# A change to a kernel

A Trainium2 kernel in raw Bass. Each change is traced through the code before it is run; then its result is given, and at the end why.

## The inputs

From the reference program:

~~~python
kernel_name = 'mk_conv_preact_d2_conv_nhwc192_r2_d35baf'
~~~

The reference program's inputs, by name, type and shape:

~~~text
x: float32 [2, 128, 128, 96]
L0_conv_w_qkv: float32 [1, 1, 96, 288]
L0_conv_b_qkv: float32 [288]
L0_conv_w_dw: float32 [3, 3, 1, 288]
L0_conv_b_dw: float32 [288]
L0_conv_temperature: float32 [1, 4, 1, 1]
L0_conv_w_out: float32 [1, 1, 96, 96]
L0_conv_b_out: float32 [96]
~~~

## The kernel

This version passes the check below. Parts that the changes do not touch are left out, as marked.

~~~python
from contextlib import ExitStack
import concourse.bass as bass
from concourse import mybir
ALU = mybir.AluOpType
ACT = mybir.ActivationFunctionType
X = mybir.AxisListType.X
F32 = mybir.dt.float32
F16 = mybir.dt.float16
BF16 = mybir.dt.bfloat16
I32 = mybir.dt.int32
U32 = mybir.dt.uint32
P = 128
B, H, W, C = 2, 128, 128, 96
HEADS = 4
HC = C // HEADS
CV = C + 1
GN = 32
GC = C // GN
TAPS = [(dy, dx) for dy in range(3) for dx in range(3)]
WSCALE = 1024.0
PLANE = W * C
MG = 16
MC = 8
KK = 9
MR = MC * KK
HM, WM = W - 2, C - 2
ROUND = 1.5 * 2.0 ** 23
BIG = 1.0e30
TWO_ONES = 0x3C003C00
PADW = W + 2
XCR = C + 6
QROWS = 32
NQ = H // QROWS
def by_planes(d):
    return d.rearrange("y (x c) -> x y c", c=C)
class Count:
    def __init__(self, eng, sem):
        self.eng, self.sem, self.n = eng, sem, 0
    def done(self, ins):
        self.n += 1
        ins.then_inc(self.sem, 1)
        return self.n
    def then_wait(self, ins):
        self.eng.wait_ge(self.sem, self.done(ins))
def chunk_stats(nc, img, row, stats, q, groups):
    for g in groups:
        last = nc.vector.bn_stats(stats[:, g, bass.ds(q, 1), :].rearrange("p a s -> p (a s)"),
                                  img[:, bass.ds(row, QROWS), GC * g:GC * g + GC])
    return last
# ... lines 50 to 62 left out
def group_stats(nc, dve, c, stats, dev, part, ps, mom, ready, summed, rooted):
# ... lines 64 to 73 left out
    c.then_wait(nc.vector.reciprocal(mom[:, 1, :], mom[:, 1, :]))
def group_stats_sums(nc, pe, k, part, ps, ready, summed):
    for step, line in ((0, 3), (1, 1)):
        pe.wait_ge(ready, step + 1)
        nc.tensor.matmul(ps[:, step, :], k["mean_ones"][:, :], part[:, line, :], start=True,
                         stop=True).then_inc(summed, 1)
def group_stats_root(nc, act, k, ps, mom, summed, rooted):
    act.wait_ge(summed, 2)
    nc.scalar.activation(mom[:, 1, :], ps[:, 1, :], ACT.Sqrt, bias=k["eps"][:, 0:1]).then_inc(rooted, 1)
STACKS = 13
def stack_weights(eng, hi, lo, wa, wb, wc, sem):
    def move(dst, src):
        eng.dma_start(dst, src).then_inc(sem, 16)
# ... lines 87 to 95 left out
def load_image(eng, x_image, img, loaded, chunks=range(NQ)):
    for q in chunks:
        rows = slice(QROWS * q, QROWS * q + QROWS)
        eng.dma_start(img[:, rows, :], x_image.rearrange("y x c -> x y c")[:, rows, :]).then_inc(loaded[q], 16)
def prepare(nc, k, ins, x, img, img_in):
    with ExitStack() as ctx:
        sb = lambda n, s, d: ctx.enter_context(nc.sbuf_tensor(n, s, d))
        sem = lambda n: ctx.enter_context(nc.semaphore(n))
# ... lines 104 to 111 left out
        ps_wv = ctx.enter_context(nc.psum_tensor("ps_wv", [C, 2, 512], F32))
# ... lines 113 to 118 left out
        def _(sp):
            sp.dma_start(w_aug[0:C, :], ins["w_qkv"].rearrange("a b c o -> (a b c) o")).then_inc(weights_in, 16)
            sp.dma_start(w_aug[C:CV, :], ins["b_qkv"].rearrange("(a o) -> a o", a=1)).then_inc(weights_in, 16)
            sp.dma_start(dw_all[:].rearrange("p t o -> p (t o)"),
                         ins["w_dw"].rearrange("a b c o -> c (a b o)").to_broadcast([CV, KK * 3 * C])
                         ).then_inc(weights_in, 16)
            sp.dma_start(b_dw[C:CV, :], ins["b_dw"].rearrange("(a o) -> a o", a=1)).then_inc(weights_in, 16)
            sp.dma_start(k["w_out"][:, :], ins["w_out"].rearrange("a b c o -> (a b c) o")).then_inc(weights_in, 16)
            sp.dma_start(k["b_out"][C:CV, :], ins["b_out"].rearrange("(a o) -> a o", a=1)).then_inc(weights_in, 16)
            for h in range(HEADS):
                sp.dma_start(k["temp"][HC * h:HC * h + HC, :],
                             ins["temperature"].rearrange("a h b c -> (a b c) h")[:, h:h + 1]
                             .to_broadcast([HC, 1])).then_inc(weights_in, 16)
            load_image(sp, x[0], img, img_in, range(NQ // 2))
            sp.wait_ge(split, 1)
            stack_weights(sp, wqk_hi, wqk_lo, k["wa"], k["wb"], k["wc"], stacked)
            load_image(sp, x[0], img, img_in, range(NQ // 2, NQ))
            sp.wait_ge(stacked, 16 * STACKS)
        @block.gpsimd
        def _(pool):
            nc.gpsimd.memset(k["ident"][:, :], 0.0)
            nc.gpsimd.memset(k["same_head"][:, :], 0.0)
            nc.gpsimd.memset(k["order"][:, :], 0.0)
            nc.gpsimd.memset(k["same_block"][:, :], 1.0)
            nc.gpsimd.memset(k["group_planes"][:, :], 1.0)
            nc.gpsimd.memset(k["mean_ones"][:, :], 1.0 / P)
            nc.gpsimd.memset(k["zeros"][:, :], 0.0)
            nc.gpsimd.memset(k["eps"][:, :], 1e-5)
            nc.gpsimd.memset(k["plus_round"][:, :], ROUND)
            nc.gpsimd.memset(k["minus_round"][:, :], -ROUND)
            nc.gpsimd.iota(plane_i[:, :], [[0, 1]], base=0, channel_multiplier=1)
            nc.gpsimd.iota(iota_i[:, :], [[1, 32]], base=0, channel_multiplier=0).then_inc(zeroed, 1)
            pool.wait_ge(zeroed, 1)
            nc.gpsimd.affine_select(k["ident"][:, :], k["ident"][:, :], [[-1, P]], ALU.not_equal, 1.0,
                                    base=0, channel_multiplier=1)
            nc.gpsimd.affine_select(k["order"][:, :], k["order"][:, :], [[-1, MC], [-MC, 3], [-3 * MC, 3]],
                                    ALU.not_equal, 1.0, base=0, channel_multiplier=1)
            nc.gpsimd.affine_select(k["same_head"][:, :], k["same_head"][:, :], [[-HC, HEADS], [0, HC]],
                                    ALU.is_ge, -BIG, base=0, channel_multiplier=1)
            nc.gpsimd.affine_select(k["same_block"][:, :], k["same_block"][:, :], [[-MC, KK], [0, MC]],
                                    ALU.is_ge, 0.0, base=0, channel_multiplier=1)
            nc.gpsimd.affine_select(k["group_planes"][:, :], k["group_planes"][:, :], [[1, P]],
                                    ALU.is_ge, 0.0, base=0, channel_multiplier=-MC).then_inc(zeroed, 1)
            pool.wait_ge(zeroed, 2)
            nc.gpsimd.affine_select(k["group_planes"][:, :], k["group_planes"][:, :], [[-1, P]],
                                    ALU.is_ge, 0.0, base=MC - 1, channel_multiplier=MC)
            nc.gpsimd.affine_select(k["same_head"][:, :], k["same_head"][:, :], [[HC, HEADS], [0, HC]],
                                    ALU.is_ge, -BIG, base=HC - 1, channel_multiplier=-1)
            nc.gpsimd.affine_select(k["same_block"][:, :], k["same_block"][:, :], [[MC, KK], [0, MC]],
                                    ALU.is_ge, 0.0, base=MC - 1, channel_multiplier=-1).then_inc(pooled, 1)
        @block.vector
        def _(dve):
            c = Count(dve, dve_own)
            dve.wait_ge(pooled, 1)
            nc.vector.tensor_scalar(k["minus_ident"][:, :], k["ident"][:, :], -1.0, None, ALU.mult)
            nc.vector.tensor_copy(k["iota"][:, :], iota_i[:, :])
            nc.vector.tensor_copy(k["group_base"][:, :], plane_i[:, :])
            nc.vector.tensor_reduce(k["own"][:, :], k["ident"][0:MR, 0:MR].rearrange("p (j d) -> p d j", d=MC), X,
                                    ALU.add)
            c.then_wait(nc.vector.tensor_scalar(plane_i[:, :], plane_i[:, :], MC - 1, None, ALU.bitwise_and))
            plane_f = k["plane_f"]
            c.then_wait(nc.vector.tensor_copy(plane_f[:, :], plane_i[:, :]))
            nc.vector.tensor_scalar(k["group_base"][:, :], k["group_base"][:, :], plane_f[:, :], float(PLANE),
                                    ALU.subtract, ALU.mult)
            for half_ in range(2):
                nc.vector.tensor_scalar(k["own_block"][:, half_, :], k["iota"][:, 0:KK], -float(half_),
                                        plane_f[:, :], ALU.add, ALU.is_equal)
            for s in range(KK):
                last = nc.vector.tensor_scalar(k["second_block"][:, s:s + 1], plane_f[:, :], float(MC - s), None,
                                               ALU.is_ge)
            c.then_wait(last)
            nc.vector.tensor_scalar(k["first_part"][:, :], k["second_block"][:, :], -1.0, 1.0, ALU.mult, ALU.add)
            dve.wait_ge(weights_in, 16 * 10)
            c.then_wait(nc.vector.tensor_tensor(w_full[:], dw_all[:],
                                                w_aug[:].unsqueeze(1).to_broadcast([CV, KK, 3 * C]), ALU.mult))
            c.then_wait(nc.vector.tensor_tensor(w_full[C:CV, 4, :], w_full[C:CV, 4, :], b_dw[C:CV, :], ALU.add))
            dve.sem_inc(made, 1)
            dve.wait_ge(rounded, 1)
            nc.vector.scalar_tensor_tensor(wqk_lo[:], w_full[:, :, 0:2 * C], WSCALE, wqk_hi[:], ALU.mult,
                                           ALU.subtract).then_inc(split, 1)
            dve.wait_ge(turned, 1)
            nc.vector.tensor_copy(k["wv_t"][:, 0:5, :], ps_wv[:, 0, 0:5 * CV].rearrange("p (t c) -> p t c", c=CV))
            c.then_wait(nc.vector.tensor_copy(k["wv_t"][:, 5:9, :],
                                              ps_wv[:, 1, 0:4 * CV].rearrange("p (t c) -> p t c", c=CV)))
        @block.scalar
        def _(act):
            act.wait_ge(made, 1)
            nc.scalar.activation(wqk_hi[:], w_full[:, :, 0:2 * C], ACT.Copy, scale=WSCALE).then_inc(rounded, 1)
        @block.tensor
        def _(pe):
            pe.wait_ge(pooled, 1)
            pe.wait_ge(made, 1)
            for t in range(KK):
                last = nc.tensor.transpose(ps_wv[:, t // 5, (t % 5) * CV:(t % 5) * CV + CV],
                                           w_full[:, t, 2 * C:3 * C], k["ident"][0:CV, 0:CV])
            last.then_inc(turned, 1)
ATT_SEMS = ("stat_ready", "stat_summed", "stat_rooted", "a_dve", "padded", "ones_made", "ones_in", "turned",
            "normed", "hi_done", "lo_done", "mom_row", "mom_col", "conv_done", "qk_hi", "qk_lo", "gram_done",
            "gram_out", "att", "att_pe", "att_act", "wf_split", "wf_in", "outs", "evac") \
    + tuple(f"img_in{q}" for q in range(NQ)) + ("rows_ready0", "rows_ready1", "parts_in0", "parts_in1")
def attention(nc, b, k, x, img, x1_dram, x1_out, sems):
    UNITS = H // 4
    PAIRS = H // 2
    MOVES = 6
    with ExitStack() as ctx:
        sb = lambda n, s, d: ctx.enter_context(nc.sbuf_tensor(f"{n}{b}", s, d))
        psum = lambda n, s: ctx.enter_context(nc.psum_tensor(f"{n}{b}", s, F32))
# ... lines 226 to 229 left out
        low = sb("low", [C, 2, 4, PADW], F16)
        part = sb("part", [P, 4, GN], F32)
        mom = sb("mom", [P, 2, GN], F32)
        mom_c = sb("mom_c", [1, 2, C], F32)
        mom_t = sb("mom_t", [C, 2], F32)
        qk = sb("qk", [P, 2, 2, 4 * C], F16)
        gram = sb("gram", [C, 7 * C], F32)
        sc = sb("sc", [C, C], F32)
        sq = sb("sq", [C, 2, C], F32)
        small = sb("small", [C, 12], F32)
        probs = sb("probs", [C, C], F32)
        mix = sb("mix", [C, C], F32)
        wf = sb("wf", [CV, KK, C], F32)
        wf_hi = sb("wf_hi", [CV, KK, C], F16)
        wf_lo = sb("wf_lo", [CV, KK, C], F16)
        wfa, wfb = sb("wfa", [P, KK, C], F16), sb("wfb", [P, KK, C], F16)
        wfc = sb("wfc", [XCR, 3, C], F16)
        ps = [psum(f"ps_a{j}_", [P, 512]) for j in range(2)]
        ps_g = [psum(f"ps_g{j}_", [P, 512]) for j in range(2)]
        ps_s = psum("ps_s", [P, 2, GN])
        ps_w = psum("ps_w", [P, 2, 512])
        (stat_ready, stat_summed, stat_rooted, dve_own, padded, ones_made, ones_in, turned, normed, hi_done, lo_done,
         mom_row, mom_col, conv_done, qk_hi, qk_lo, gram_done, gram_out, att, att_pe, att_act, wf_split, wf_in,
         outs, evac) = (
            sems[n] for n in ATT_SEMS[:25])
        img_in = [sems[f"img_in{q}"] for q in range(NQ)]
        rows_ready = [sems[f"rows_ready{j}"] for j in range(2)]
        parts_in = [sems[f"parts_in{j}"] for j in range(2)]
        xcol = x[b].rearrange("y x c -> x y c")
        flat = lambda t: t.rearrange("p y x -> p (y x)")
        block = ctx.enter_context(nc.Block())
        @block.sync
        def _(sp):
            def load_rows(u, s, first=False):
                if b > 0:
                    if not first:
                        sp.wait_ge(turned, u - 1)
                    sp.dma_start(img[:, bass.ds(u * 4, 4), :], xcol[:, bass.ds(u * 4, 4), :]
                                 ).then_inc(rows_ready[s], 16)
            def spread(u, s):
                sp.wait_ge(lo_done, u + 1)
                rows = bass.ds(u * (4 * PADW) + PADW, 4 * PADW)
                lo = lambda c, d: low[32 * c:32 * c + 32, s].rearrange("p y x -> p (y x)")[:, d:4 * PADW]
                sp.dma_start(flat(xb[0:C])[:, rows], flat(xa[0:C])[:, rows]).then_inc(parts_in[s], 16)
                sp.dma_start(flat(xa[C:P])[:, rows], lo(0, 0)).then_inc(parts_in[s], 16)
                sp.dma_start(flat(xb[C:P])[:, rows], lo(1, 0)).then_inc(parts_in[s], 16)
                for dx in range(3):
                    sp.dma_start(flat(xc[32 * dx:32 * dx + 32])[:, bass.ds(u * (4 * PADW) + PADW, 4 * PADW - dx)],
                                 lo(2, dx)).then_inc(parts_in[s], 16)
            load_rows(0, 0, True)
            load_rows(1, 1, True)
            sp.wait_ge(ones_made, 3)
            for j in range(1, 6):
                sp.dma_start(flat(xc[C + j:C + j + 1])[:, 0:(H + 2) * PADW - 2],
                             flat(xc[C:C + 1])[:, j % 3:(H + 2) * PADW - 2 + j % 3]).then_inc(ones_in, 16)
            sp.wait_ge(padded, 1)
            with sp.Fori(0, UNITS // 2 - 1) as i:
                for s in range(2):
                    load_rows(i * 2 + (s + 2), s)
                    spread(i * 2 + s, s)
            for s in range(2):
                spread(UNITS - 2 + s, s)
            sp.wait_ge(wf_split, 1)
            stack_weights(sp, wf_hi, wf_lo, wfa, wfb, wfc, wf_in)
            for q in range(NQ):
                sp.wait_ge(evac, (q + 1) * (QROWS // 4))
                rows = slice(QROWS * q, QROWS * q + QROWS)
                sp.dma_start(by_planes(x1_dram)[:, rows, :], img[:, rows, :]).then_inc(x1_out, 16)
        @block.gpsimd
        def _(pool):
            nc.gpsimd.memset(low[:].rearrange("p s y x -> p (s y x)").bitcast(U32), 0).then_inc(ones_made, 1)
            pool.wait_ge(ones_made, 1)
            nc.gpsimd.memset(flat(xc[C:CV]).bitcast(U32), TWO_ONES).then_inc(ones_made, 1)
            pool.wait_ge(ones_made, 2)
            for border in (xc[C:CV, 0, :], xc[C:CV, H + 1, :], xc[C:CV, 1:H + 1, 0:1], xc[C:CV, 1:H + 1, W + 1:W + 2]):
                last = nc.gpsimd.memset(border, 0.0)
            last.then_inc(ones_made, 1)
            pool.wait_ge(ones_made, 3)
            for t, n in ((xa, P), (xb, P), (xc, C)):
                for row in (0, H + 1):
                    last = nc.gpsimd.memset(t[0:n, row, :], 0.0)
            for col in (0, W + 1):
                last = nc.gpsimd.memset(xa[0:C, 1:H + 1, col:col + 1], 0.0)
            last.then_inc(padded, 1)
        @block.vector
        def _(dve):
            c = Count(dve, dve_own)
            if b == 0:
                for q in range(NQ):
                    dve.wait_ge(img_in[q], 16)
# ... lines 320 to 324 left out
            dve.sem_inc(mom_row, 1)
            dve.wait_ge(mom_col, 1)
            c.then_wait(nc.vector.tensor_copy(mom_t[:, :], ps[0][0:C, 0:2]))
            dve.wait_ge(ones_made, 1)
            def norm(u, s, first=False):
                dve.wait_ge(turned, u + 1)
                if not first:
                    dve.wait_ge(hi_done, u - 1)
                    dve.wait_ge(lo_done, u - 1)
                nc.vector.tensor_scalar(z[:, s, :], ps_w[0:C, s, :], mom_t[:, 0:1], mom_t[:, 1:2], ALU.subtract,
                                        ALU.mult).then_inc(normed, 1)
            def low_part(u, s, first=False):
                dve.wait_ge(hi_done, u + 1)
                if not first:
                    dve.wait_ge(parts_in[s], (u - s) * (8 * MOVES))
                nc.vector.tensor_tensor(low[:, s, :, 1:W + 1], z[:, s, :].rearrange("p (y x) -> p y x", x=W),
                                        xa[0:C, bass.ds(u * 4 + 1, 4), 1:W + 1], ALU.subtract
                                        ).then_inc(lo_done, 1)
            def qk_low(u, s):
                dve.wait_ge(qk_hi, u + 1)
                nc.vector.tensor_tensor(qk[:, s, :, 2 * C:4 * C],
                                        ps[s][:, 0:4 * C].rearrange("p (r o) -> p r o", r=2),
                                        qk[:, s, :, 0:2 * C], ALU.subtract).then_inc(qk_lo, 1)
            norm(0, 0, True)
            norm(1, 1, True)
            low_part(0, 0, True)
# ... lines 351 to 355 left out
                    qk_low(i * 4 + 2 * s, 0)
                    qk_low(i * 4 + (2 * s + 1), 1)
            for u in range(PAIRS - 4, PAIRS):
                qk_low(u, u % 2)
            dve.wait_ge(gram_out, 1)
            g = lambda j: gram[:, j * C:j * C + C]
            nc.vector.tensor_tensor(sc[:, :], g(0), g(2), ALU.add)
            nc.vector.scalar_tensor_tensor(sq[:, 0, :], g(3), 2.0, g(1), ALU.mult, ALU.add)
            c.then_wait(nc.vector.scalar_tensor_tensor(sq[:, 1, :], g(6), 2.0, g(5), ALU.mult, ALU.add))
            c.then_wait(nc.vector.tensor_tensor(sc[:, :], sc[:, :], g(4), ALU.add))
            c.then_wait(nc.vector.tensor_tensor(sq[:], sq[:], k["ident"][0:C, 0:C].unsqueeze(1)
                                                .to_broadcast([C, 2, C]), ALU.mult))
            c.then_wait(nc.vector.tensor_reduce(small[:, 0:2], sq[:], X, ALU.add))
            dve.sem_inc(att, 1)
            dve.wait_ge(att_act, 1)
            c.then_wait(nc.vector.tensor_scalar(small[:, 2:4], small[:, 2:4], 1e-12 * WSCALE, None, ALU.max))
            c.then_wait(nc.vector.reciprocal(small[:, 4:6], small[:, 2:4]))
            nc.vector.tensor_scalar(sc[:, :], sc[:, :], small[:, 4:5], None, ALU.mult)
            c.then_wait(nc.vector.tensor_tensor(small[:, 6:7], small[:, 5:6], k["temp"][:, :], ALU.mult))
            dve.sem_inc(att, 1)
            dve.wait_ge(att_pe, 1)
            c.then_wait(nc.vector.scalar_tensor_tensor(sc[:, :], ps[0][0:C, 0:C], small[:, 6:7],
                                                       k["same_head"][:, :], ALU.mult, ALU.add))
            c.then_wait(nc.vector.tensor_reduce(small[:, 7:8], sc[:, :], X, ALU.max))
            c.then_wait(nc.vector.tensor_scalar(small[:, 8:9], small[:, 7:8], -1.0, None, ALU.mult))
            dve.sem_inc(att, 1)
            dve.wait_ge(att_act, 2)
            c.then_wait(nc.vector.reciprocal(small[:, 10:11], small[:, 9:10]))
            c.then_wait(nc.vector.tensor_scalar(probs[:, :], probs[:, :], small[:, 10:11], None, ALU.mult))
            dve.sem_inc(att, 1)
            dve.wait_ge(att_act, 4)
            c.then_wait(nc.vector.tensor_tensor(wf[C:CV, 4, :], wf[C:CV, 4, :], k["b_out"][C:CV, :], ALU.add))
            dve.sem_inc(att, 1)
            dve.wait_ge(att_act, 5)
            nc.vector.scalar_tensor_tensor(wf_lo[:], wf[:], WSCALE, wf_hi[:], ALU.mult, ALU.subtract
                                           ).then_inc(wf_split, 1)
            def add_rows(u, s):
                dve.wait_ge(outs, u + 1)
                rows = img[:, bass.ds(u * 4, 4), :]
                nc.vector.scalar_tensor_tensor(rows, ps[s][:, 0:4 * C].rearrange("p (y c) -> p y c", c=C),
                                               1.0 / WSCALE, rows, ALU.mult, ALU.add).then_inc(evac, 1)
            PER = QROWS // 4
            for j in range(PER):
                add_rows(j, j % 2)
            with dve.Fori(1, NQ) as q:
                dve.wait_ge(evac, q * PER)
                for j in range(PER):
                    add_rows(q * PER + j, j % 2)
                    chunk_stats(nc, img, q * QROWS - QROWS, k["stats"], q - 1,
                                range(GN // PER * j, GN // PER * (j + 1)))
            dve.wait_ge(evac, UNITS)
            c.then_wait(chunk_stats(nc, img, H - QROWS, k["stats"], NQ - 1, range(GN)))
        @block.scalar
        def _(act):
            group_stats_root(nc, act, k, ps_s, mom, stat_summed, stat_rooted)
            def high(u, s):
                act.wait_ge(normed, u + 1)
                nc.scalar.activation(xa[0:C, bass.ds(u * 4 + 1, 4), 1:W + 1],
                                     z[:, s, :].rearrange("p (y x) -> p y x", x=W), ACT.Copy).then_inc(hi_done, 1)
            def qk_high(u, s, first=False):
                act.wait_ge(conv_done, u + 1)
                if not first:
                    act.wait_ge(gram_done, u - 1)
                nc.scalar.activation(qk[:, s, :, 0:2 * C], ps[s][:, 0:4 * C].rearrange("p (r o) -> p r o", r=2),
                                     ACT.Copy).then_inc(qk_hi, 1)
            high(0, 0)
            high(1, 1)
            for s in range(2):
                high(s + 2, s)
                qk_high(2 * s, 0, s == 0)
                qk_high(2 * s + 1, 1, s == 0)
            with act.Fori(1, UNITS // 2 - 1) as i:
                for s in range(2):
                    high(i * 2 + (s + 2), s)
                    qk_high(i * 4 + 2 * s, 0)
                    qk_high(i * 4 + (2 * s + 1), 1)
            for u in range(PAIRS - 4, PAIRS):
                qk_high(u, u % 2)
            act.wait_ge(gram_done, PAIRS + 1)
            nc.scalar.activation(gram[:, 0:4 * C], ps_g[0][0:C, 0:4 * C], ACT.Copy)
            nc.scalar.activation(gram[:, 4 * C:7 * C], ps_g[1][0:C, 0:3 * C], ACT.Copy).then_inc(gram_out, 1)
            act.wait_ge(att, 1)
            nc.scalar.activation(small[:, 2:4], small[:, 0:2], ACT.Sqrt).then_inc(att_act, 1)
            act.wait_ge(att, 3)
            nc.scalar.activation(probs[:, :], sc[:, :], ACT.Exp, bias=small[:, 8:9],
                                 accum_out=small[:, 9:10]).then_inc(att_act, 1)
            act.wait_ge(att_pe, 2)
            nc.scalar.activation(mix[:, :], ps[1][0:C, 0:C], ACT.Copy).then_inc(att_act, 1)
            act.wait_ge(att_pe, 3)
            nc.scalar.activation(wf[:, 0:5, :], ps_w[0:CV, 0, 0:5 * C].rearrange("p (t o) -> p t o", o=C), ACT.Copy)
            nc.scalar.activation(wf[:, 5:9, :], ps_w[0:CV, 1, 0:4 * C].rearrange("p (t o) -> p t o", o=C),
                                 ACT.Copy).then_inc(att_act, 1)
            act.wait_ge(att, 5)
            nc.scalar.activation(wf_hi[:], wf[:], ACT.Copy, scale=WSCALE).then_inc(att_act, 1)
        @block.tensor
        def _(pe):
            def turn(u, s, first=False):
                if b > 0:
                    pe.wait_ge(rows_ready[s], (u - s) * 8 + 16)
                elif u % (QROWS // 4) == 0:
                    pe.wait_ge(img_in[u // (QROWS // 4)], 16)
                if not first:
                    pe.wait_ge(normed, u - 1)
                for r in range(4):
                    last = nc.tensor.transpose(ps_w[0:C, s, r * W:r * W + W], img[:, 4 * u + r, :], k["ident"][:, :])
                last.then_inc(turned, 1)
            def conv(bank, y, rows, wa, wb, wc, n, sem_):
                for r in range(rows):
                    out = bank[:, r * n:r * n + n]
                    for t, (dy, dx) in enumerate(TAPS):
                        row = y + r + dy
                        nc.tensor.matmul(out, xa[:, row, dx:dx + W], wa[:, t, :], start=(t == 0), stop=False)
                        nc.tensor.matmul(out, xb[:, row, dx:dx + W], wb[:, t, :], start=False, stop=False)
                    for dy in range(3):
                        last = nc.tensor.matmul(out, xc[:, y + r + dy, 0:W], wc[:, dy, :],
                                                start=False, stop=(dy == 2))
                last.then_inc(sem_, 1)
            def conv_qk(u, s, first=False):
                if not first:
                    pe.wait_ge(qk_lo, u - 1)
                conv(ps[s], u * 2, 2, k["wa"], k["wb"], k["wc"], 2 * C, conv_done)
            def grams(u, s):
                pe.wait_ge(qk_lo, u + 1)
                for r in range(2):
                    q = lambda j: qk[:, s, r, j * C:j * C + C]
                    mm = lambda out, a, c_: nc.tensor.matmul(out, a, c_, start=False, stop=False,
                                                             skip_group_check=True)
                    mm(ps_g[0][0:C, 0:4 * C], q(1), qk[:, s, r, :])
                    mm(ps_g[1][0:C, 0:C], q(3), q(0))
                    last = mm(ps_g[1][0:C, C:3 * C], q(0),
                              qk[:, s, r, :].rearrange("p (a o) -> p a o", a=2)[:, :, 0:C])
                last.then_inc(gram_done, 1)
            def rows_spread(u, s):
                pe.wait_ge(parts_in[s], (u - s) * (8 * MOVES) + 16 * MOVES)
            turn(0, 0, True)
            turn(1, 1, True)
            group_stats_sums(nc, pe, k, part, ps_s, stat_ready, stat_summed)
            pe.wait_ge(mom_row, 1)
            for j in range(2):
                last = nc.tensor.matmul(ps[0][0:C, j:j + 1], mom_c[0:1, j, :], k["ident"][0:1, 0:1], start=True,
                                        stop=True)
            last.then_inc(mom_col, 1)
            for bank in ps_g:
                nc.tensor.matmul(bank[0:C, 0:4 * C], k["zeros"][:, 0:C], k["zeros"][:, 0:4 * C], start=True,
                                 stop=False, skip_group_check=True)
            turn(2, 0)
            pe.wait_ge(padded, 1)
            pe.wait_ge(ones_in, 16 * 5)
            rows_spread(0, 0)
            conv_qk(0, 0, True)
            rows_spread(1, 1)
# ... lines 507 to 521 left out
                    grams(i * 4 + 2 * s, 0)
            rows_spread(UNITS - 1, 1)
            for u in range(PAIRS - 4, PAIRS):
                conv_qk(u, u % 2)
                grams(u - 1, (u - 1) % 2)
            grams(PAIRS - 1, 1)
            for bank in ps_g:
                last = nc.tensor.matmul(bank[0:C, 0:4 * C], k["zeros"][:, 0:C], k["zeros"][:, 0:4 * C],
                                        start=False, stop=True, skip_group_check=True)
            last.then_inc(gram_done, 1)
            pe.wait_ge(att, 2)
            nc.tensor.transpose(ps[0][0:C, 0:C], sc[:, :], k["ident"][0:C, 0:C]).then_inc(att_pe, 1)
            pe.wait_ge(att, 4)
            nc.tensor.matmul(ps[1][0:C, 0:C], probs[:, :], k["w_out"][:, :], start=True, stop=True
                             ).then_inc(att_pe, 1)
            pe.wait_ge(att_act, 3)
            for t in range(KK):
                last = nc.tensor.matmul(ps_w[0:CV, t // 5, (t % 5) * C:(t % 5) * C + C], k["wv_t"][:, t, :],
                                        mix[:, :], start=True, stop=True)
            last.then_inc(att_pe, 1)
            def conv_out(u, s, first=False):
                if not first:
                    pe.wait_ge(evac, u - 1)
                conv(ps[s], u * 4, 4, wfa, wfb, wfc, C, outs)
            pe.wait_ge(wf_in, 16 * STACKS)
            conv_out(0, 0, True)
            conv_out(1, 1, True)
            for u in range(2, UNITS):
                conv_out(u, u % 2)
def motif_grams(nc, b, k, img, f_dram, x1_out, att_sems):
    with ExitStack() as ctx:
        sb = lambda n, s, d: ctx.enter_context(nc.sbuf_tensor(f"{n}{b}", s, d))
        psum = lambda n, s: ctx.enter_context(nc.psum_tensor(f"{n}{b}", s, F32))
        sem = lambda n: ctx.enter_context(nc.semaphore(f"{n}{b}"))
# ... lines 556 to 573 left out
        both = sb("both", [P, 2, 3, KK], F32)
# ... lines 575 to 583 left out
        PER = 6
        PIECES = (MC, MC, 2 * MC, 4 * MC, 4 * MC, 4 * MC)
        starts = [sum(PIECES[:j]) for j in range(len(PIECES))]
        ON_DVE = 2
# ... lines 588 to 590 left out
        def _(sp):
            if b + 1 < B:
                for s_ in att_sems.values():
                    sp.sem_clear(s_)
            def load(g, s, first=False):
                if not first:
                    sp.wait_ge(lo_done, g - 1)
                for ki in range(3):
                    sp.dma_start(stage[s][0:HM, ki], f[ki:ki + HM, bass.ds(g * MC, MC), :]
                                 ).then_inc(stage_in[s], 16)
            for j in range(4):
                sp.wait_ge(f_done, min(j, 2) + 1)
                load(j, j % 2, j < 2)
            with sp.Fori(1, MG // 4) as q:
                sp.wait_ge(f_done, q + 3)
                for j in range(4):
                    load(q * 4 + j, j % 2)
            sp.wait_ge(x1_out, 16 * NQ)
            sp.wait_ge(f_out, 16 * MG)
        @block.gpsimd
        def _(pool):
            pool.wait_ge(f_done, ON_DVE)
            for j in range(ON_DVE, len(PIECES)):
                pool.wait_ge(sub_done, j + 1)
                fg = f[:, starts[j]:starts[j] + PIECES[j], :].rearrange("p y (g j) -> p y g j", j=GC)
                nc.gpsimd.tensor_tensor(fg, fg, mom[:, 1, :].unsqueeze(1).unsqueeze(3)
                                        .to_broadcast([P, PIECES[j], GN, GC]), ALU.mult).then_inc(f_done, 1)
        @block.scalar
        def _(act):
            group_stats_root(nc, act, k, ps_s, mom, summed, rooted)
            def high(i, s, first):
                act.wait_ge(stage_in[s], i * 48 + 48)
                if not first:
                    act.wait_ge(main_done, i * 2 + (s - 1))
                nc.scalar.activation(by_shift(patches[s], 0), stage[s][0:HM], ACT.Copy).then_inc(hi_done, 1)
            def halve(i, s, first):
                act.wait_ge(main_done, i * 2 + (s + 1))
                if not first:
                    act.wait_ge(a_done, i * 2 + (s - 1))
                nc.scalar.activation(half[:, s, :], ps_a[s][0:MR, 0:MR], ACT.Copy, scale=0.5).then_inc(half_done, 1)
            def store(g):
                planes = bass.ds(g * MC, MC)
                act.dma_start(by_planes(f_dram)[:, planes, :], f[:, planes, :]).then_inc(f_out, 16)
            for s in range(2):
                high(0, s, True)
                store(s)
            for s in range(2):
                halve(0, s, True)
                high(1, s, False)
                store(2 + s)
            with act.Fori(1, MG // 2 - 1) as i:
                for s in range(2):
                    halve(i, s, False)
                    high(i + 1, s, False)
                    store(i * 2 + (2 + s))
            for s in range(2):
                halve(MG // 2 - 1, s, False)
            for step, dst in enumerate((g_turn, g_all)):
                for j in range(3):
                    n = min(PER, MG - PER * j)
                    act.wait_ge(post_pe, 3 * step + j + 1)
                    nc.scalar.activation(dst[:, PER * j:PER * j + n, :],
                                         ps_t[j][0:MR, 0:n * MR].rearrange("p (g r) -> p g r", r=MR),
                                         ACT.Copy).then_inc(post_act, 1)
        @block.tensor
        def _(pe):
            group_stats_sums(nc, pe, k, part, ps_s, ready, summed)
            def grams(i, s, first):
                pe.wait_ge(lo_done, i * 2 + (s + 1))
                if not first:
                    pe.wait_ge(a_done, i * 2 + (s - 1))
                for w in range(WM):
                    cols = slice(3 * MC * w, 3 * MC * w + MR)
                    last = nc.tensor.matmul(ps_a[s][0:MR, 0:2 * MR], patches[s][0:HM, 0, cols],
                                            patches[s][0:HM, :, cols], start=(w == 0), stop=(w == WM - 1))
                last.then_inc(main_done, 1)
            grams(0, 0, True)
            grams(0, 1, True)
            with pe.Fori(1, MG // 2) as i:
                grams(i, 0, False)
                grams(i, 1, False)
            pe.wait_ge(a_done, MG)
            for g in range(MG):
                last = nc.tensor.matmul(ps_t[g // PER][0:MR, (g % PER) * MR:(g % PER) * MR + MR], g_half[:, g, :],
                                        k["order"][:, :], start=True, stop=True)
                if g % PER == PER - 1 or g == MG - 1:
                    last.then_inc(post_pe, 1)
            for g in range(MG):
                if g % PER == 0:
                    pe.wait_ge(post_act, g // PER + 1)
                out = ps_t[g // PER][0:MR, (g % PER) * MR:(g % PER) * MR + MR]
                nc.tensor.matmul(out, g_turn[:, g, :], k["order"][:, :], start=True, stop=False)
                last = nc.tensor.matmul(out, k["order"][:, :], g_turn[:, g, :], start=False, stop=True)
                if g % PER == PER - 1 or g == MG - 1:
                    last.then_inc(post_pe, 1)
            pe.wait_ge(pick_pe, 1)
            nc.tensor.matmul(ps_a[0][0:MR, 0:MG * MC], k["same_block"][:, :],
                             tmp[:].rearrange("p g d -> p (g d)"), start=True, stop=True).then_inc(post_pe, 1)
            pe.wait_ge(pick_pe, 2)
            nc.tensor.transpose(ps_a[1][0:MG, 0:MR], mn[:, :], k["ident"][0:MR, 0:MR]).then_inc(post_pe, 1)
            pe.wait_ge(picks, 1)
            nc.tensor.matmul(ps_s[:].rearrange("p a g -> p (a g)")[:, 0:3 * KK], k["group_planes"][:, :],
                             block_picks[:].rearrange("g v j -> g (v j)"), start=True, stop=True
                             ).then_inc(picks_spread, 1)
# ... lines 695 to 707 left out
            def low(i, s):
                dve.wait_ge(hi_done, i * 2 + (s + 1))
                nc.vector.tensor_tensor(by_shift(patches[s], 1), stage[s][0:HM], by_shift(patches[s], 0),
                                        ALU.subtract).then_inc(lo_done, 1)
# ... lines 712 to 779 left out
def motif_terms(nc, b, k, x, f_dram, x1_dram, out):
    R = 16
    N = H // R
    SLOTS = 4
    NR = R + 2
    BR = 4
    PRODS, RNDS = 4, 3
    with ExitStack() as ctx:
        sb = lambda n, s, d: ctx.enter_context(nc.sbuf_tensor(f"{n}{b}", s, d))
        sem = lambda n: ctx.enter_context(nc.semaphore(f"{n}{b}"))
# ... lines 790 to 802 left out
        scale = sb("scale", [P, KK], F32)
        index_f = sb("index_f", [P, 2, N], F32)
        index = sb("index", [P, 2, N], I32)
        acc = [ctx.enter_context(nc.psum_tensor(f"acc{s}_{b}", [P, R // BR, 512], F32)) for s in range(2)]
# ... lines 807 to 816 left out
        STATS_PER, STATS_AT, LOAD_AT = 13, 19, 6
        after = {i: number[(i, KK - 1)] + 1 for i in range(N)}
        first_row = lambda i: max(R * i - 2, 0)
        last_row = lambda i: min(R * i + R - 1, HM - 1)
        def product_made(eng, n):
            eng.wait_ge(prod_p if on_pool[n] else prod_v, sum(p == on_pool[n] for p in on_pool[:n + 1]))
# ... lines 823 to 839 left out
        def run(i):
            a = (first_row(i) - (R * i - 2)) * C
            return slice(a, a + (last_row(i) - first_row(i)) * C + WM)
# ... lines 843 to 845 left out
        def _(sp):
            def load_rows(dst, src, i, sem_):
                sp.dma_start(dst[:, i % SLOTS, :], src[:, R * i * C:(R * i + R) * C]).then_inc(sem_[i % SLOTS], 16)
            def load_next(q, piece):
                rows, slot = QROWS // 4, QROWS * (q % 2)
                if q >= 2 and piece == 0:
                    sp.wait_ge(next_stats, q - 1)
                sp.dma_start(x_next[:, slot + rows * piece:slot + rows * (piece + 1), :],
                             x[b + 1].rearrange("y x c -> x y c")[:, QROWS * q + rows * piece:
                                                                  QROWS * q + rows * (piece + 1), :]
                             ).then_inc(next_in[q % 2], 16)
            def store(i):
                sp.wait_ge(out_ready, i + 1)
                sp.dma_start(out_p[:, R * i * C:(R * i + R) * C], x1c[:, i % SLOTS, :]
                             ).then_inc(stored[i % SLOTS], 16)
            for i in range(2):
                load_rows(fc, f_dram, i, fc_in)
            for n, (i, sh) in enumerate(steps):
                if sh >= 1:
                    if sh == 1:
                        sp.wait_ge(near2_in[i % SLOTS], 16 * (i // SLOTS + 1))
                    product_made(sp, n - 2)
                    sp.dma_start(near[MC - sh:P:MC, i % SLOTS, run(i)], near2[MC - sh:P:MC, i % SLOTS, run(i)]
                                 ).then_inc(moved[i % 2], 16)
                if sh == 5 and i + 2 < N:
                    if i >= 2:
                        product_made(sp, number[(i - 2, KK - 1)])
                        product_made(sp, number[(i - 2, KK - 2)])
                        if b == 1:
                            sp.wait_ge(fold, i - 1)
                    load_rows(fc, f_dram, i + 2, fc_in)
                if i >= 2 and sh == 2:
                    store(i - 2)
                if sh == 1 and i < 2:
                    load_rows(x1c, x1_dram, i, x1_in)
                q, part = (n - LOAD_AT) // STATS_PER, (n - LOAD_AT) % STATS_PER
                if b + 1 < B and 0 <= q < NQ and part in (0, 3, 6, 9):
                    load_next(q, part // 3)
                if sh == 4 and i + 2 < N:
                    if i >= 2:
                        sp.wait_ge(stored[(i + 2) % SLOTS], 16 * ((i + 2) // SLOTS))
                    load_rows(x1c, x1_dram, i + 2, x1_in)
            for i in range(N - 2, N):
                store(i)
            for j in range(SLOTS):
                sp.wait_ge(stored[j], 16 * (N // SLOTS))
        @block.gpsimd
        def _(pool):
            def gather(i, second):
                s = i % SLOTS
                pool.indirect_dma_start(
                    (near2 if second else near)[:, s, run(i)], None, f_dram.rearrange("y (e o) -> (y e) o", o=1),
                    bass.IndirectOffsetOnAxis(ap=index[:, second, i:i + 1], axis=0)
                ).then_inc((near2_in if second else near_in)[s], 16)
            nc.gpsimd.memset(near[:, 0, 0:2 * C], 0.0).then_inc(edged, 1)
            pool.wait_ge(indexed, 1)
            for second in range(2):
                gather(0, second)
                gather(1, second)
            for n, (i, sh) in enumerate(steps):
                if sh in (1, 3) and i + 2 < N:
                    if sh == 1 and i >= 2:
                        product_made(pool, number[(i - 2, KK - 1)])
                        product_made(pool, number[(i - 2, KK - 2)])
                    if sh == 1 and i + 2 == N - 1:
                        nc.gpsimd.memset(near[:, (i + 2) % SLOTS, R * C:NR * C], 0.0).then_inc(edged, 1)
                    gather(i + 2, sh // 2)
                if on_pool[n]:
                    product_inputs(pool, n)
                    product(nc.gpsimd, n).then_inc(prod_p, 1)
        @block.vector
        def _(dve):
# ... lines 918 to 970 left out
            LAG = 2
# ... lines 972 to 989 left out
        def _(act):
            act.wait_ge(scaled, 1)
            for n, (i, sh) in enumerate(steps):
                product_made(act, n)
                if n >= 2:
                    act.wait_ge(rnd_done, n - 1)
                nc.scalar.activation(rnd_m[:, n % 2], prod[:, n % PRODS], ACT.Identity,
                                     bias=k["plus_round"][:, 0:1], scale=scale[:, sh:sh + 1]).then_inc(rm_done, 1)
                act.wait_ge(rm_done, n + 1)
                if n >= RNDS:
                    act.wait_ge(acc_done, n - RNDS + 1)
                nc.scalar.activation(rnd[:, n % RNDS], rnd_m[:, n % 2], ACT.Identity,
                                     bias=k["minus_round"][:, 0:1]).then_inc(rnd_done, 1)
        @block.tensor
        def _(pe):
            for n, (i, sh) in enumerate(steps):
                dx = TAPS[sh][1]
                bank = acc[i % 2]
                if sh == 0:
                    if i >= 2:
                        pe.wait_ge(out_ready, i - 1)
                    for m in range(R // BR):
                        nc.tensor.matmul(bank[:, m, 0:BR * C], k["zeros"][:, 0:P], k["zeros"][:, 0:BR * C],
                                         start=True, stop=False, skip_group_check=True)
                o = lambda m: bank[:, m, 0:BR * C].rearrange("p (r c) -> p r c", c=C)[:, :, dx:dx + WM]
                pe.wait_ge(rnd_done, n + 1)
                for m in range(R // BR):
                    nc.tensor.matmul(o(m), k["ident"][:, :], rnd[:, n % RNDS, BR * m:BR * m + BR, :], start=False,
                                     stop=False, skip_group_check=True)
                pe.wait_ge(over_done, n + 1)
                for m in range(R // BR):
                    last = nc.tensor.matmul(o(m), k["minus_ident"][:, :], over[:, n % 2, BR * m:BR * m + BR, :],
                                            start=False, stop=(sh == KK - 1), skip_group_check=True)
                last.then_inc(acc_done, 1)
def build(nc, x, w_qkv, b_qkv, w_dw, b_dw, temperature, w_out, b_out, out):
    f_dram = [nc.dram_tensor(f"f_planes{b}", (H, PLANE), F32).ap() for b in range(B)]
    x1_dram = [nc.dram_tensor(f"x1_planes{b}", (H, PLANE), F32).ap() for b in range(B)]
    ins = dict(w_qkv=w_qkv, b_qkv=b_qkv, w_dw=w_dw, b_dw=b_dw, temperature=temperature, w_out=w_out, b_out=b_out)
    with ExitStack() as ctx:
        sb = lambda n, s, d: ctx.enter_context(nc.sbuf_tensor(n, s, d))
        k = dict(
            ident=sb("ident", [P, P], F32), minus_ident=sb("minus_ident", [P, P], BF16),
# ... lines 1032 to 1044 left out
        x1_out = [ctx.enter_context(nc.semaphore(f"x1_out{b}")) for b in range(B)]
        att_sems = {n: ctx.enter_context(nc.semaphore(n)) for n in ATT_SEMS}
        for b in range(B):
            with nc.sbuf_tensor(f"img{b}", [P, H, C], F32) as img:
# ... lines 1049 to 1053 left out
_INS = ["x", "L0_conv_w_qkv", "L0_conv_b_qkv", "L0_conv_w_dw", "L0_conv_b_dw", "L0_conv_temperature",
        "L0_conv_w_out", "L0_conv_b_out"]
def kernel(**inputs):
# ... lines 1057 to 1062 left out
    for name in _INS:
        a = np.ascontiguousarray(inputs[name])
        arrays[f"in_{name}"] = a
        args.append(nc.dram_tensor(f"in_{name}", a.shape, my.dt.from_np(a.dtype), kind="ExternalInput").ap())
    out = nc.dram_tensor("out_0", (B, H, W, C), F32, kind="ExternalOutput").ap()
# ... lines 1068 to 1071 left out
~~~

## The check

Each version is built for the chip and then run in the instruction-level simulator with its race detector on. The run must end, and the outputs must be finite and agree with the reference within bounds. A version can fail by a data race, a semaphore race, a deadlock, NaN or inf, wrong values, a read of memory that it has not written, or a refusal by the build. The simulator fills memory that was never written with NaN and refuses most reads of bytes that still belong to an earlier tile.

## Change 1, to the kernel above

~~~diff
--- before.py
+++ after.py
@@ -214,7 +214,8 @@
             last.then_inc(turned, 1)
 ATT_SEMS = ("stat_ready", "stat_summed", "stat_rooted", "a_dve", "padded", "ones_made", "ones_in", "turned",
             "normed", "hi_done", "lo_done", "mom_row", "mom_col", "conv_done", "qk_hi", "qk_lo", "gram_done",
-            "gram_out", "att", "att_pe", "att_act", "wf_split", "wf_in", "outs", "evac") \
+            "gram_out", "att", "att_pe", "att_act", "wf_split", "wf_in", "outs", "evac",
+            "sq_made", "sq_added") \
     + tuple(f"img_in{q}" for q in range(NQ)) + ("rows_ready0", "rows_ready1", "parts_in0", "parts_in1")
 def attention(nc, b, k, x, img, x1_dram, x1_out, sems):
     UNITS = H // 4
@@ -233,9 +234,10 @@
         mom_c = sb("mom_c", [1, 2, C], F32)
         mom_t = sb("mom_t", [C, 2], F32)
         qk = sb("qk", [P, 2, 2, 4 * C], F16)
-        gram = sb("gram", [C, 7 * C], F32)
+        squares = sb("squares", [P, 2, 4 * C], F32)
+        sq_sum = sb("sq_sum", [P, 4 * C], F32)
+        gram = sb("gram", [C, 3 * C], F32)
         sc = sb("sc", [C, C], F32)
-        sq = sb("sq", [C, 2, C], F32)
         small = sb("small", [C, 12], F32)
         probs = sb("probs", [C, C], F32)
         mix = sb("mix", [C, C], F32)
@@ -250,8 +252,8 @@
         ps_w = psum("ps_w", [P, 2, 512])
         (stat_ready, stat_summed, stat_rooted, dve_own, padded, ones_made, ones_in, turned, normed, hi_done, lo_done,
          mom_row, mom_col, conv_done, qk_hi, qk_lo, gram_done, gram_out, att, att_pe, att_act, wf_split, wf_in,
-         outs, evac) = (
-            sems[n] for n in ATT_SEMS[:25])
+         outs, evac, sq_made, sq_added) = (
+            sems[n] for n in ATT_SEMS[:27])
         img_in = [sems[f"img_in{q}"] for q in range(NQ)]
         rows_ready = [sems[f"rows_ready{j}"] for j in range(2)]
         parts_in = [sems[f"parts_in{j}"] for j in range(2)]
@@ -310,7 +312,19 @@
                     last = nc.gpsimd.memset(t[0:n, row, :], 0.0)
             for col in (0, W + 1):
                 last = nc.gpsimd.memset(xa[0:C, 1:H + 1, col:col + 1], 0.0)
-            last.then_inc(padded, 1)
+            nc.gpsimd.memset(sq_sum[:, :], 0.0).then_inc(padded, 1)
+            def add_squares(u, s, first=False):
+                pool.wait_ge(sq_made, u + 1)
+                if not first:
+                    pool.wait_ge(sq_added, u)
+                nc.gpsimd.tensor_tensor(sq_sum[:, :], sq_sum[:, :], squares[:, s, :], ALU.add
+                                        ).then_inc(sq_added, 1)
+            pool.wait_ge(padded, 1)
+            add_squares(0, 0, True)
+            add_squares(1, 1)
+            with pool.Fori(1, PAIRS // 2) as i:
+                for s in range(2):
+                    add_squares(i * 2 + s, s)
         @block.vector
         def _(dve):
             c = Count(dve, dve_own)
@@ -359,14 +373,8 @@
                 qk_low(u, u % 2)
             dve.wait_ge(gram_out, 1)
             g = lambda j: gram[:, j * C:j * C + C]
-            nc.vector.tensor_tensor(sc[:, :], g(0), g(2), ALU.add)
-            nc.vector.scalar_tensor_tensor(sq[:, 0, :], g(3), 2.0, g(1), ALU.mult, ALU.add)
-            c.then_wait(nc.vector.scalar_tensor_tensor(sq[:, 1, :], g(6), 2.0, g(5), ALU.mult, ALU.add))
-            c.then_wait(nc.vector.tensor_tensor(sc[:, :], sc[:, :], g(4), ALU.add))
-            c.then_wait(nc.vector.tensor_tensor(sq[:], sq[:], k["ident"][0:C, 0:C].unsqueeze(1)
-                                                .to_broadcast([C, 2, C]), ALU.mult))
-            c.then_wait(nc.vector.tensor_reduce(small[:, 0:2], sq[:], X, ALU.add))
-            dve.sem_inc(att, 1)
+            c.then_wait(nc.vector.tensor_tensor(sc[:, :], g(0), g(1), ALU.add))
+            c.then_wait(nc.vector.tensor_tensor(sc[:, :], sc[:, :], g(2), ALU.add))
             dve.wait_ge(att_act, 1)
             c.then_wait(nc.vector.tensor_scalar(small[:, 2:4], small[:, 2:4], 1e-12 * WSCALE, None, ALU.max))
             c.then_wait(nc.vector.reciprocal(small[:, 4:6], small[:, 2:4]))
@@ -418,6 +426,9 @@
                     act.wait_ge(gram_done, u - 1)
                 nc.scalar.activation(qk[:, s, :, 0:2 * C], ps[s][:, 0:4 * C].rearrange("p (r o) -> p r o", r=2),
                                      ACT.Copy).then_inc(qk_hi, 1)
+                if not first:
+                    act.wait_ge(sq_added, u - 1)
+                nc.scalar.activation(squares[:, s, :], ps[s][:, 0:4 * C], ACT.Square).then_inc(sq_made, 1)
             high(0, 0)
             high(1, 1)
             for s in range(2):
@@ -432,11 +443,10 @@
             for u in range(PAIRS - 4, PAIRS):
                 qk_high(u, u % 2)
             act.wait_ge(gram_done, PAIRS + 1)
-            nc.scalar.activation(gram[:, 0:4 * C], ps_g[0][0:C, 0:4 * C], ACT.Copy)
-            nc.scalar.activation(gram[:, 4 * C:7 * C], ps_g[1][0:C, 0:3 * C], ACT.Copy).then_inc(gram_out, 1)
-            act.wait_ge(att, 1)
-            nc.scalar.activation(small[:, 2:4], small[:, 0:2], ACT.Sqrt).then_inc(att_act, 1)
-            act.wait_ge(att, 3)
+            nc.scalar.activation(gram[:, :], ps_g[0][0:C, 0:3 * C], ACT.Copy).then_inc(gram_out, 1)
+            act.wait_ge(gram_done, PAIRS + 2)
+            nc.scalar.activation(small[:, 2:4], ps_g[1][0:C, 0:2], ACT.Sqrt, scale=float(P)).then_inc(att_act, 1)
+            act.wait_ge(att, 2)
             nc.scalar.activation(probs[:, :], sc[:, :], ACT.Exp, bias=small[:, 8:9],
                                  accum_out=small[:, 9:10]).then_inc(att_act, 1)
             act.wait_ge(att_pe, 2)
@@ -445,7 +455,7 @@
             nc.scalar.activation(wf[:, 0:5, :], ps_w[0:CV, 0, 0:5 * C].rearrange("p (t o) -> p t o", o=C), ACT.Copy)
             nc.scalar.activation(wf[:, 5:9, :], ps_w[0:CV, 1, 0:4 * C].rearrange("p (t o) -> p t o", o=C),
                                  ACT.Copy).then_inc(att_act, 1)
-            act.wait_ge(att, 5)
+            act.wait_ge(att, 4)
             nc.scalar.activation(wf_hi[:], wf[:], ACT.Copy, scale=WSCALE).then_inc(att_act, 1)
         @block.tensor
         def _(pe):
@@ -473,6 +483,7 @@
             def conv_qk(u, s, first=False):
                 if not first:
                     pe.wait_ge(qk_lo, u - 1)
+                    pe.wait_ge(sq_made, u - 1)
                 conv(ps[s], u * 2, 2, k["wa"], k["wb"], k["wc"], 2 * C, conv_done)
             def grams(u, s):
                 pe.wait_ge(qk_lo, u + 1)
@@ -480,10 +491,8 @@
                     q = lambda j: qk[:, s, r, j * C:j * C + C]
                     mm = lambda out, a, c_: nc.tensor.matmul(out, a, c_, start=False, stop=False,
                                                              skip_group_check=True)
-                    mm(ps_g[0][0:C, 0:4 * C], q(1), qk[:, s, r, :])
-                    mm(ps_g[1][0:C, 0:C], q(3), q(0))
-                    last = mm(ps_g[1][0:C, C:3 * C], q(0),
-                              qk[:, s, r, :].rearrange("p (a o) -> p a o", a=2)[:, :, 0:C])
+                    mm(ps_g[0][0:C, 0:2 * C], q(1), qk[:, s, r, :].rearrange("p (a o) -> p a o", a=2)[:, :, 0:C])
+                    last = mm(ps_g[0][0:C, 2 * C:3 * C], q(3), q(0))
                 last.then_inc(gram_done, 1)
             def rows_spread(u, s):
                 pe.wait_ge(parts_in[s], (u - s) * (8 * MOVES) + 16 * MOVES)
@@ -495,9 +504,8 @@
                 last = nc.tensor.matmul(ps[0][0:C, j:j + 1], mom_c[0:1, j, :], k["ident"][0:1, 0:1], start=True,
                                         stop=True)
             last.then_inc(mom_col, 1)
-            for bank in ps_g:
-                nc.tensor.matmul(bank[0:C, 0:4 * C], k["zeros"][:, 0:C], k["zeros"][:, 0:4 * C], start=True,
-                                 stop=False, skip_group_check=True)
+            nc.tensor.matmul(ps_g[0][0:C, 0:3 * C], k["zeros"][:, 0:C], k["zeros"][:, 0:3 * C], start=True,
+                             stop=False, skip_group_check=True)
             turn(2, 0)
             pe.wait_ge(padded, 1)
             pe.wait_ge(ones_in, 16 * 5)
@@ -525,13 +533,17 @@
                 conv_qk(u, u % 2)
                 grams(u - 1, (u - 1) % 2)
             grams(PAIRS - 1, 1)
-            for bank in ps_g:
-                last = nc.tensor.matmul(bank[0:C, 0:4 * C], k["zeros"][:, 0:C], k["zeros"][:, 0:4 * C],
-                                        start=False, stop=True, skip_group_check=True)
+            nc.tensor.matmul(ps_g[0][0:C, 0:3 * C], k["zeros"][:, 0:C], k["zeros"][:, 0:3 * C], start=False,
+                             stop=True, skip_group_check=True).then_inc(gram_done, 1)
+            pe.wait_ge(sq_added, PAIRS)
+            for j in range(2):
+                for r in range(2):
+                    last = nc.tensor.matmul(ps_g[1][0:C, j:j + 1], sq_sum[:, (2 * r + j) * C:(2 * r + j + 1) * C],
+                                            k["mean_ones"][:, 0:1], start=(r == 0), stop=(r == 1))
             last.then_inc(gram_done, 1)
-            pe.wait_ge(att, 2)
+            pe.wait_ge(att, 1)
             nc.tensor.transpose(ps[0][0:C, 0:C], sc[:, :], k["ident"][0:C, 0:C]).then_inc(att_pe, 1)
-            pe.wait_ge(att, 4)
+            pe.wait_ge(att, 3)
             nc.tensor.matmul(ps[1][0:C, 0:C], probs[:, :], k["w_out"][:, :], start=True, stop=True
                              ).then_inc(att_pe, 1)
             pe.wait_ge(att_act, 3)
~~~

### Trace

1. The hunks in order.
 - `ATT_SEMS` gains `sq_made` and `sq_added` at positions 25 and 26.
 - SBUF: `squares` [P,2,384] F32 and `sq_sum` [P,384] F32 are added, `gram` shrinks from 7C to 3C, and `sq` is removed.
 - The unpacking now takes `ATT_SEMS[:27]`.
 - Pool: `memset(sq_sum)` now carries `padded`, followed by 64 `add_squares`.
 - Vector: `sc` is summed from three blocks, and the diagonal norms and one `sem_inc(att, 1)` go.
 - Scalar: a `Square` of `ps[s]` per unit, one copy out of `ps_g[0]`, `Sqrt` straight from `ps_g[1][0:C, 0:2]`, and `att` waits 3→2 and 5→4.
 - Tensor: `conv_qk` waits `sq_made`; `grams` uses two matmuls into `ps_g[0]`; only that bank is opened and closed; four matmuls make the norms in `ps_g[1]`; `att` waits 2→1 and 4→3.

2. Names and space. The old tuple held 25 names and the new one holds 27, in matching order. Clearing between batches uses `att_sems.values()`, so both new semaphores are included. SBUF growth is 3072+1536-1536-768 = 2304 bytes per partition. Some allocations are left out, so no exact total can be formed; the growth is small.

3. Pool start. Does `padded` still cover the borders? The same queue issues the `xa` memsets and then the `sq_sum` memset. The Trainium skill's page on PSUM calls the GpSimd queue strict FIFO, while its GPSIMD page warns that consecutive instructions are no barrier between Q7 cores. That page also says an instruction completes only when all eight cores have finished. Each core processes its share in order, so the last completion covers the earlier memsets. Pool itself waits for `padded` before its first add, so the zero seed is written.

4. Accumulation chain. Unit 0 waits `sq_made >= 1`. Unit 1 waits `sq_made >= 2` and `sq_added >= 1`. `Fori(1, 32)` runs units 2 to 63, with unit 63 waiting 64 and 63. The in-place read of `sq_sum` is therefore ordered. Both operands and the output are F32 in SBUF, which Pool may access.

5. `squares` reuse. Scalar at u=2 waits `sq_added >= 1`, so unit 0 has been consumed; at u=63 it waits 62, so unit 61 has been consumed. Units 0 and 1 use fresh slots. Pool depends only on `sq_made`, so this forms no cycle. The slot closes.

6. Bank reuse by Tensor. At u=2, `conv_qk` waits `qk_lo >= 1` and `sq_made >= 1`, so both readers of unit 0 have finished with `ps[0]`. At u=63 it waits 62, covering unit 61. The later transpose into `ps[0]` and matmul into `ps[1]` follow `pe.wait_ge(sq_added, PAIRS)`, which implies every Square is done.

7. Two readers of one bank. `qk_hi` is incremented before the Square, and Vector's `qk_low` waits only `qk_hi`. Scalar's Square and Vector's subtract may then read `ps[s]` together. Neither writes it, so no bytes are raced. The Trainium skill's PSUM page nevertheless reports read against read on one bank and quadrant as `PSUM_COLLISION` on the chip. Nothing here shows whether the simulator's detector counts two reads. This stays an open risk from unit 0.

8. Handshake counts. Vector's increments of `att` are now: row scale and `small[:, 6:7]` (1), negated maximum (2), probabilities (3), bias (4). Tensor waits 1 and 3; Scalar waits 2 and 4. `att_act` remains Sqrt 1, Exp 2, mix 3, wf 4, hi 5. `gram_done` receives 64, then 65 from the closing matmul, then 66 from the norms; Scalar waits 65 and 66. No deadlock follows.

9. PSUM flags. The three gram blocks fit in 288 columns of `ps_g[0]`, which one `start=True` zero matmul opens. In `ps_g[1]`, j=0 uses start on r=0 and adds r=1. Then j=1 starts, clearing bits but not data, after column 0 is complete. Each norm matmul has K=128, M=96, N=1, which is legal. The mean of 1/P is undone by `scale=float(P)`.

10. Gram content. `q(1)` is the high part of the second 96 channels and `q(3)` its low part. The first matmul gives second-high against first-high and first-low; the second gives second-low against first-high. The sum g0+g1+g2 equals the old g(0)+g(2)+g(4). Rows of `sc` still index the second half (k); columns index the first half (q).

11. Norm order. Previously `sq[:, 0, :]` came from `g(3)` and `g(1)`, both products of `q(1)`, so column 0 was the second half's norm. `sq[:, 1, :]` came from `g(6)` and `g(5)`, products of `q(0)`, so column 1 was the first half's norm.
 Does the new code keep this? A `ps[s]` row has r at offset 2C·r, first half then second half. The slice `sq_sum[:, (2 * r + j) * C:(2 * r + j + 1) * C]` gives columns 0:96 and 192:288 for j=0, both first half. For j=1 it gives 96:192 and 288:384, both second half. Column 0 of `ps_g[1]` is therefore the first half's norm, the reverse of before.

12. Consumers. `Sqrt` keeps the order into `small[:, 2:4]`, and the reciprocals go to 4:6. `tensor_scalar(sc, sc, small[:, 4:5])` scales rows of the second half by the first half's inverse norm. After the transpose, `small[:, 6:7]`, built from `small[:, 5:6]`, scales first-half rows by the second half's inverse norm. Entry (i, j) is divided by |k_i|·|q_j| instead of |q_i|·|k_j|. These agree only if norm ratios match across channels, which separately weighted channels do not provide. Everything remains finite.

13. Effect. The wrong logits pass through Exp, `mix`, `wf` and the output convolution into x1, whose later stages select blocks and round. The high/low splits suggest those stages tolerate little error, though the exact bounds are not shown.

14. Weighing. The swapped norms are certain on every schedule and give finite wrong results. The shared bank read would be met earlier if the detector counts read against read, but no memory contents change through it. Waits, slots and counts otherwise close. The forecast is wrong values, with a bank conflict as the main alternative.

Verdict before the run: it gives wrong values (chance of passing: 8 in 100).

### Result

The version failed with a data race.

~~~text
PsumBankConflict: PSUM bank conflict (core 0): DVE READ(ps_a0_0) and the earlier Activation READ(ps_a0_0) both use PSUM bank 0, partitions 0-31, and nothing orders them: the earlier instruction is Activation instruction #7 and engine DVE is only synchronized with Activation instructions through #6.
Prior Instruction I-1253 : ACT Activation out=[dt.float32@squares0_set:[[768, 128], [1, 384]]] in=[dt.float32@ps_a0_0_set:[[512, 128], [1, 384]], 0, 1, 0] func=ActivationFunctionType.Square  update:S[sq_made]++1
Current Instruction I-585 : DVE TensorTensor wait:S[qk_hi]>=R[DVE_tmp_582] out=[dt.float16@qk0_set+192:[[1536, 128], [384, 2], [1, 192]]] in=[dt.float32@ps_a0_0_set:[[512, 128], [1, 384]], dt.float16@qk0_set:[[1536, 128], [384, 2], [1, 192]]] op=AluOpType.subtract  update:S[qk_lo]++1
~~~

## Trying a fix

Step 7 found this: I-585, DVE's subtract in `qk_low`, waits only `qk_hi`, which covers Activation through #6, while Square #7 (I-1253) still reads `ps_a0_0`, bank 0, partitions 0-31. `qk_low` must wait `sq_made`. Step 11's swapped norm columns are mended too.

~~~diff
--- before.py
+++ after.py
@@ -357,4 +357,5 @@
             def qk_low(u, s):
                 dve.wait_ge(qk_hi, u + 1)
+                dve.wait_ge(sq_made, u + 1)
                 nc.vector.tensor_tensor(qk[:, s, :, 2 * C:4 * C],
                                         ps[s][:, 0:4 * C].rearrange("p (r o) -> p r o", r=2),
@@ -539,5 +540,5 @@
             for j in range(2):
                 for r in range(2):
-                    last = nc.tensor.matmul(ps_g[1][0:C, j:j + 1], sq_sum[:, (2 * r + j) * C:(2 * r + j + 1) * C],
+                    last = nc.tensor.matmul(ps_g[1][0:C, j:j + 1], sq_sum[:, (2 * r + 1 - j) * C:(2 * r + 2 - j) * C],
                                             k["mean_ones"][:, 0:1], start=(r == 0), stop=(r == 1))
             last.then_inc(gram_done, 1)
~~~

Count u + 1 on `sq_made` puts Square u before subtract u, in both banks. That Square waits only for its convolution and for Pool's `sq_added`, so the added wait closes no cycle. The reversed slice gives 96:192 and 288:384 for j=0, the second half that `small[:, 4:5]` must scale. No space is added. What remains is an ordering slip in left-out lines or a tight bound on the new norms' rounding. Chance of passing: 84 in 100.

The patched version passed the check.

The run confirms that the two edits together pass; it tests neither alone, and the patched version was not run on a chip. The added wait cures the conflict. It gives up the overlap of the subtract with the Square, and the subtract now also follows the Square's `act.wait_ge(sq_added, u - 1)`. That the Square "waits only for its convolution and for Pool's `sq_added`" is false from unit 2 on: `act.wait_ge(gram_done, u - 1)` stands ahead of it in Scalar's queue too. No cycle follows, since the grams it counts, through unit u - 2, need earlier subtracts and other earlier work, not subtract u or a later one.

## Why change 1 failed

Two engines on one PSUM bank and quadrant need an order, reads against reads included: the rule is on the Trainium skill's PSUM page. Before the change the Copy was Scalar's only read of the bank per unit, so `qk_hi` covered it.

A chip would be harmed where the reads overlap: the page reports wrong data for this pairing. This kernel was not run on a chip.

The trace in hindsight. Step 7 found the exact pair, then left it open with "Nothing here shows whether the simulator's detector counts two reads". The PSUM page counts two reads on one bank and quadrant as a collision, and the check fails a version by a data race. The printed lines, with no wait between the two reads, and that page were enough to call the pair a fault; that the detector reports it was shown by the run.

Step 14 then ranked the pair below the norms on the ground that "no memory contents change through it". The page speaks against that weight: colliding readers mostly receive wrong data. The conflict also needs no compared output to show.

The swap in steps 11 and 12 is a real second fault by the arithmetic, and the patched version does not have it. Whether the swap alone exceeds the bounds was not run.

To carry over. When a second read of a PSUM bank is added on one engine after the instruction that signals another engine, check that the other engine's wait covers the new read too, even if both only read. An unordered pair of accesses by two engines on one bank and quadrant is already the fault, whichever of the two reads or writes.
